# A change to a kernel

A Trainium2 kernel in raw Bass. Each change is traced through the code before it is run; then its result is given, and at the end why.

## The inputs

From the reference program:

~~~python
kernel_name = 'mk_adj_resnorm_d2_adj_r2_647bff'
_drawn_inputs = setup_inputs
def setup_inputs(seed: int=0):
    np.random.seed(seed)
    _w = jnp.asarray
    def _rec_inputs():
        import jax
        import jax.numpy as jnp
        _gk = jax.random.key(seed)
        x = -0.0002928 + 1 * jax.random.normal(jax.random.fold_in(_gk, 1), (2048, 512), jnp.float32)
        _w = (1.0 + jnp.arange(2048, dtype=jnp.float32)) ** (-0.5)
        _w = _w / _w.mean()
        _pij = jnp.clip(0.0078125 * _w[:, None] * _w[None, :], 0.0, 1.0)
        _a = jax.random.uniform(jax.random.fold_in(_gk, 2), (2048, 2048)) < _pij
        _af = _a.astype(jnp.float32)
        adj = _af
        return (x, adj)
    x, adj = _rec_inputs()
    def _L0_gnn_setup():
        import jax, jax.numpy as jnp
        import numpy as np
        N = 2048
        D_IN = 512
        H = 16
        DH = D_IN // H
        ALPHA = 0.2
        MASK_VAL = -65500.0
        key = jax.random.key(seed)
        ks = jax.random.split(key, 7)
        x = jax.random.normal(ks[0], (N, D_IN), dtype=jnp.float32)
        adj = jax.random.randint(ks[1], (N, N), 0, 2).astype(jnp.float32)
        s = 1.0 / np.sqrt(D_IN)
        W_seq = jax.random.normal(ks[2], (D_IN, D_IN), dtype=jnp.float32) * s
        a1 = jax.random.normal(ks[3], (DH,), dtype=jnp.float32) / np.sqrt(DH)
        a2 = jax.random.normal(ks[4], (DH,), dtype=jnp.float32) / np.sqrt(DH)
        W_out = jax.random.normal(ks[5], (D_IN, D_IN), dtype=jnp.float32) * s
        b_out = jax.random.normal(ks[6], (D_IN,), dtype=jnp.float32) * 0.01
        return {'x': x, 'adj': adj, 'W_seq': W_seq, 'a1': a1, 'a2': a2, 'W_out': W_out, 'b_out': b_out}
    _L0_gnn_all = _L0_gnn_setup()
    _L0_gnn_in = {k: v for k, v in _L0_gnn_all.items() if k in ('W_seq', 'a1', 'a2', 'W_out', 'b_out')}
    del _L0_gnn_all
    def _L1_gnn_setup():
        import jax, jax.numpy as jnp
        import numpy as np
        N = 4096
        D = 512
        def adjacent_mat(adj):
            adj = adj + jnp.eye(adj.shape[0], dtype=adj.dtype)
            deg = jnp.sum(adj, axis=1)
            dinv = jnp.where(deg > 0, deg ** (-0.5), 0.0).astype(adj.dtype)
            return dinv[:, None] * adj * dinv[None, :]
        key = jax.random.key(seed)
        k1, k2 = jax.random.split(key)
        x = jax.random.normal(k1, (N, D), dtype=jnp.float32)
        Coefficient2 = 1e-08 * jnp.ones((N, N), dtype=jnp.float32)
        A = jax.random.uniform(k2, (N, N), dtype=jnp.float32)
        return {'x': x, 'Coefficient2': Coefficient2, 'A': A}
    _L1_gnn_all = _L1_gnn_setup()
    _L1_gnn_in = {k: v for k, v in _L1_gnn_all.items() if k in ()}
    del _L1_gnn_all
    return {'x': x, 'adj': adj, 'L0_gnn_W_seq': _L0_gnn_in['W_seq'], 'L0_gnn_a1': _L0_gnn_in['a1'], 'L0_gnn_a2': _L0_gnn_in['a2'], 'L0_gnn_W_out': _L0_gnn_in['W_out'], 'L0_gnn_b_out': _L0_gnn_in['b_out']}
def setup_inputs(seed=0):
    import zlib
    import numpy as np
    out = dict(_drawn_inputs(seed))
    spreads = {}
    factors = {}
    for name, (base, spread) in spreads.items():
        noise = np.random.default_rng([zlib.crc32(name.encode()), seed]).standard_normal(out[name].shape)
        drawn = base * np.exp(spread * noise) if base else spread * noise
        out[name] = jnp.asarray(drawn.astype(out[name].dtype))
    for name, factor in factors.items():
        out[name] = (out[name] * factor).astype(out[name].dtype)
    return out
~~~

## The kernel

This version passes the check below. Parts that the changes do not touch are left out, as marked.

~~~python
import numpy as np
import concourse.bass as bass
from concourse import mybir
from contextlib import ExitStack
def gat_then_normalised_adjacency(nc, x, adj, w_seq, a1, a2, w_out, b_out, out, s1_rows, nonempty_row):
    f32, bf16, f16 = mybir.dt.float32, mybir.dt.bfloat16, mybir.dt.float16
    ALU, ACT, AX = mybir.AluOpType, mybir.ActivationFunctionType, mybir.AxisListType
    P = 128
    N, D = x.shape
    NT = N // P
    H = 16
    DH = D // H
    DV = DH + 1
    KC = D // P
# ... lines 15 to 17 left out
    SPLIT = 2.0 ** 11
    UNSPLIT = 1.0 / SPLIT
    TOP = 2.0 ** 14
    XS = 2.0 ** 9
    ZS = 2.0 ** 4
# ... lines 23 to 31 left out
    assert (2 * NV) % NZ == 0 and (2 * NT) % NG == 0
    ctx = ExitStack()
    with ctx:
        def sb(name, shape, dt):
            return ctx.enter_context(nc.sbuf_tensor(name, shape, dt))
        def sem(name):
            return ctx.enter_context(nc.semaphore(name))
        MT = sb("MT", [P, NT, N], bf16)
        SEQ = sb("SEQ", [P, NT, H, DV], f32)
        X1 = SEQ[:, :, :, :].rearrange("p t h d -> p t (h d)")
        RG = sb("RG", [P, 8192], f32)
# ... lines 43 to 45 left out
        RZ = sb("RZ", [P, 8192], f32)
# ... lines 47 to 56 left out
        hT, xr, vv, ee = wk[:, 0], wk[:, 1], wk[:, 2], wk[:, 3]
        wk2 = RZ[:, 6144:8192].rearrange("p (b u d) -> p b u d", b=2, u=2)
        rr, v2x = wk2[:, 0], wk2[:, 1]
        PNB = 2 * NT * 6 * DV
        RP = sb("RP", [P, 3 * NT * P], f32)
        assert PNB // 2 + NT * 5 * DV <= 3 * NT * P
        PN = RP[:, 0:PNB // 2].bitcast(f16).rearrange("p (u t c d) -> p u t c d", u=2, t=NT, c=6)
        o = PNB // 2
        T = RP[:, o:o + NT * 2 * DV].rearrange("p (t e d) -> p t e d", t=NT, e=2)
# ... lines 66 to 69 left out
        APN = RP[:, 0:2 * NT * P].rearrange("p (u t i) -> p u t i", u=2, t=NT)
        S2P = RP[:, 2 * NT * P:3 * NT * P].bitcast(bf16).rearrange("p (u t i) -> p u t i", u=2, t=NT)
        W5 = sb("W5", [P, 4, D], f32)
        WAtmp = W5[:, :, :].rearrange("p k (h d) -> p (k h) d", d=DH)
        BB = W5[:, 0, :]
        HC = W5[:, 2:4, :]
        s1T = W5[0:H, :, :].rearrange("p k d -> p (k d)")
# ... lines 77 to 86 stand in the diff
        red = sb("red", [P, 2, H], f32)
        KB = sb("KB", [P, 2, NT], f32)
        RS = sb("RS", [P, 2], f32)
        ROW = sb("ROW", [P, NT], f32)
        EMP = sb("EMP", [P, NT], f32)
        DINV = sb("DINV", [P, NT], f32)
        DSX = sb("DSX", [P, NT], f32)
        DSZ = sb("DSZ", [P, NT], f32)
        DSL = sb("DSL", [P, NT], f32)
        NEr = sb("NEr", [NT, P], bf16)
        RD = sb("RD", [P, NT], f32)
        AV = sb("AV", [P, 2, DH], f32)
        WA = sb("WA", [P, KC, 2 * H], f32)
        bst = sb("bst", [P, 2, 6], f32)
        mv = sb("mv", [P, 2, 2], f32)
        vps = sb("vps", [P, 2], f32)
        rstd = sb("rstd", [P, 2], f32)
        mhalf = sb("mhalf", [P, NT], f32)
        RMAX = bass.bass_isa.ReduceOp.max
        pb = [ctx.enter_context(nc.psum_tensor(f"bank{i}", [P, 512], f32)) for i in range(8)]
        consts = sem("consts")
# ... lines 108 to 113 left out
        wa_done = sem("wa_done")
        seq_ps = sem("seq_ps")
        s_ps = sem("s_ps")
        seq_sb = sem("seq_sb")
        s_sb = sem("s_sb")
        adjb_done = sem("adjb_done")
        mask_done = sem("mask_done")
        col_ps = sem("col_ps")
        mtA_ps = sem("mtA_ps")
        mtB_ps = sem("mtB_ps")
        mtA_sb = sem("mtA_sb")
        mtB_sb = sem("mtB_sb")
# ... lines 126 to 131 stand in the diff
        s1T_sb = sem("s1T_sb")
        s1_stored = sem("s1_stored")
        texp_in = sem("texp_in")
        texp_out = sem("texp_out")
        tabs_done = sem("tabs_done")
        ne_sb = sem("ne_sb")
        ne_stored = sem("ne_stored")
        ne_in = sem("ne_in")
# ... lines 140 to 153 left out
        deg_done = sem("deg_done")
        pow_done = sem("pow_done")
        row_done = sem("row_done")
        dscale = sem("dscale")
        wout_in = sem("wout_in")
        bb_in = sem("bb_in")
        xr_in = [sem(f"xr_in{u}") for u in range(2)]
# ... lines 161 to 168 stand in the diff
        v2x_done = sem("v2x_done")
        xh_done = sem("xh_done")
        xl_done = sem("xl_done")
        ap_in = [sem(f"ap_in{u}") for u in range(2)]
        s2_done = sem("s2_done")
        y_ps = sem("y_ps")
# ... lines 175 to 179 left out
        o2_ps = sem("o2_ps")
        ol_done = sem("ol_done")
        var2_done = sem("var2_done")
        rstd2_done = sem("rstd2_done")
        ov_done = sem("ov_done")
        out_ready = sem("out_ready")
        out_st = [sem(f"out_st{u}") for u in range(2)]
        class Steps:
            def __init__(self, s):
                self.s, self.n = s, 0
            def mark(self, ins):
                ins.then_inc(self.s, 1)
                self.n = self.n + 1
            def wait(self, eng):
                eng.wait_ge(self.s, self.n)
            def enter(self, i, start, per):
                self.base, self.start, self.per = self.n, start, per
                self.n = i * per + (self.base - start * per)
            def leave(self, end):
                self.n = self.base + (end - self.start) * self.per
        block = ctx.enter_context(nc.Block())
        DS = bass.ds
        def sums(b, n):
            return pb[b][:, 0:n * 4 * DV].rearrange("p (i e l d) -> p i e l d", i=n, e=2, l=2)
        @block.sync
        def _(sp):
            sp.dma_start(WS, w_seq.rearrange("(k p) d -> p k d", p=P)).then_inc(wseq_in, 16)
            for i, a in enumerate((a1, a2)):
                sp.dma_start(AV[:, i, :], a.rearrange("(o d) -> o d", o=1).broadcast_to([P, DH])).then_inc(a_in, 16)
            def load_x(t, u):
                sp.dma_start(xs[:, u, :], x[DS(t * P, P), :]).then_inc(x_in[u], 16)
            def load_adj(t, u):
                sp.dma_start(adj_f[:, u, :], adj[DS(t * P, P), :]).then_inc(adj_in[u], 16)
# ... lines 213 to 215 left out
            with sp.Fori(1, NT // 2) as p:
# ... lines 217 to 227 left out
            def load_s1(h, u):
                sp.dma_start(S1B[:, u, :], s1_rows[DS(h, 1), :].broadcast_to([P, N])).then_inc(s1b_in[u], 16)
# ... lines 230 to 233 left out
            sp.dma_start(NEB[:, :], nonempty_row.rearrange("(o n) -> o n", o=1).broadcast_to([P, N])).then_inc(ne_in, 16)
            with sp.Fori(1, H // 2) as p:
# ... lines 236 to 243 left out
            sp.dma_start(BB, b_out.rearrange("(o d) -> o d", o=1).broadcast_to([P, D])).then_inc(bb_in, 16)
            def load_xr(t, u):
                sp.dma_start(xr[:, u, :], x[DS(t * P, P), :]).then_inc(xr_in[u], 16)
            def load_ap(t, u):
                sp.dma_start(APN[:, u, :, :],
                             adj.rearrange("(t p) i -> p t i", p=P)[:, :, DS(t * P, P)]).then_inc(ap_in[u], 16)
# ... lines 250 to 256 left out
            with sp.Fori(1, NT // 2) as p:
                for u in range(2):
                    t = p * 2 + u
                    sp.wait_ge(var_done, t - 1)
                    load_xr(t, u)
            with sp.Fori(1, NT // 2) as p:
                for u in range(2):
                    t = p * 2 + u
                    sp.wait_ge(s2_done, t - 1)
                    load_ap(t, u)
            with sp.Fori(0, NT // 2) as p:
                for u in range(2):
                    t = p * 2 + u
                    sp.wait_ge(out_ready, t + 1)
                    sp.dma_start(out[DS(t * P, P), :], yw[:, u, :]).then_inc(out_st[u], 16)
            for u in range(2):
                sp.wait_ge(out_st[u], 16 * (NT // 2))
        @block.gpsimd
        def _(gp):
# ... lines 276 to 293 stand in the diff
                if not first:
                    gp.wait_ge(g_used, h * NT + (NG - NT))
                    gp.wait_ge(z_ready, h * NV - NV)
                    gp.wait_ge(g_ready, h * NT - NT)
                gp.tensor_copy(KB[:, u, :], S2[:, DS(h, 1), :].rearrange("p o t -> p (o t)")).then_inc(kb_ready, 1)
                seq_h = SEQ[:, :, DS(h, 1), :].rearrange("p t o d -> p t (o d)")
                for e, tab in enumerate((EE, FF)):
                    w = tab[:, DS(h, 1), :].rearrange("p o t -> p (o t)").unsqueeze(2).broadcast_to([P, NT, DV])
                    gp.tensor_tensor(V2[:, :, e, :], seq_h, w, ALU.mult).then_inc(v2_ready, 1)
            def combine(h, first=False):
                gp.wait_ge(bank_free, h * NB + 2 * NB)
                for e, tab in enumerate((AA, BBT)):
                    w = tab[:, DS(h, 1), :].rearrange("p o t -> p (o t)").unsqueeze(2).broadcast_to([P, NT, DV])
                    own.mark(gp.tensor_tensor(T[:, :, e, :], T[:, :, e, :], w, ALU.mult))
                own.wait(gp)
                if not first:
                    gp.wait_ge(hid_done, h)
                gp.tensor_tensor(ND[:, :, :], T[:, :, 0, :], T[:, :, 1, :], ALU.add).then_inc(comb_ready, 1)
# ... lines 312 to 317 stand in the diff
            with gp.Fori(1, H // 2 - 1) as p:
                own.enter(p, 1, own_per)
                for u in range(2):
                    prep(p * 2 + (u + 1), 1 - u)
                    combine(p * 2 + (u - 1))
                own.leave(H // 2 - 1)
            prep(H - 1, 1)
# ... lines 325 to 351 stand in the diff
                    last = mm(pb[4][:, 0:2 * H], xT[:, u, k * P:(k + 1) * P], WA[:, k, :], start=(k == 0), stop=(k == KC - 1))
                last.then_inc(s_ps, 1)
            def mask_tiles(t, u, banks_used=True):
                pe.wait_ge(adjb_done, t + 1)
                for j in range(NT):
                    last = mm(pb[7][:, j:j + 1], adj_b[:, u, j * P:(j + 1) * P], ones[:, 0:1], start=False, stop=True,
# ... lines 358 to 360 left out
                for half, (ps, evacuated, bank) in enumerate(((mtA_ps, mtA_sb, 5), (mtB_ps, mtB_sb, 6))):
                    if banks_used:
                        pe.wait_ge(evacuated, t)
                    bk = pb[bank][:, :].bitcast(bf16)
                    for jj in range(HALF):
                        j = half * HALF + jj
                        last = tr(bk[:, jj * P:(jj + 1) * P], mask_b[:, u, j * P:(j + 1) * P], idb[:, :])
                    last.then_inc(ps, 1)
# ... lines 369 to 376 stand in the diff
            x_transpose(2, 0)
            mask_tiles(1, 1)
            with pe.Fori(1, NT // 2 - 1) as p:
                for u in range(2):
                    t = p * 2 + u
                    seq_product(t, u)
                    x_transpose(t + 1, 1 - u)
                    mask_tiles(t, u)
            seq_product(NT - 2, 0)
            x_transpose(NT - 1, 1)
            mask_tiles(NT - 2, 0)
            seq_product(NT - 1, 1)
            mask_tiles(NT - 1, 1)
            pe.wait_ge(s_sb, NT)
            pe.wait_ge(seq_sb, NT)
            for t in range(NT):
                last = tr(pb[t // 4][0:H, (t % 4) * P:(t % 4 + 1) * P], S1[:, :, t], idf[:, :])
                if t % 4 == 3:
                    last.then_inc(s1T_ps, 1)
            tr(pb[4][0:NT, 0:P], EMP[:, :], idf[:, :]).then_inc(ne_ps, 1)
# ... lines 397 to 401 left out
            with pe.Fori(0, H // 2) as p:
                for u in range(2):
                    h = p * 2 + u
                    pe.wait_ge(pn_ready, h + 1)
                    for j in range(NT):
                        s = (u * NT + j) % NG
                        pe.wait_ge(g_ready, h * NT + (j + 1))
                        for i in range(NT):
# ... lines 410 to 412 left out
                            mm(pb[bank][:, c:c + 4 * DV], G[:, s, i * P:(i + 1) * P],
                               PN[:, u, j, 0:4, :].rearrange("p c d -> p (c d)"),
                               start=(j == 0 and i % IB == 0), stop=(j == NT - 1), skip_group_check=True)
                            last = mm(pb[bank][:, c + 2 * DV:c + 4 * DV], MT[:, j, i * P:(i + 1) * P],
# ... lines 417 to 420 left out
            pe.wait_ge(wout_in, 16)
            def hid_transpose(t, u):
                for k in range(KC):
                    last = tr(pb[u][:, k * P:(k + 1) * P], HC[:, u, k * P:(k + 1) * P], idf[:, :])
                last.then_inc(hT_ps, 1)
# ... lines 426 to 432 stand in the diff
            def hid_wait(t):
                pe.wait_ge(hc_done, t + 1)
            for t in range(2):
                hid_wait(t)
                hid_transpose(t, t)
# ... lines 438 to 441 left out
            with pe.Fori(1, NT // 2 - 1) as p:
# ... lines 443 to 450 left out
            def product(t, u, free, free_at, ready, moving, done, each=None):
                if free is not None:
                    pe.wait_ge(free, free_at)
                pe.wait_ge(ready, t + 1)
                for j in range(NT):
                    if each is not None:
                        pe.wait_ge(each, j + 1)
                    for l in range(2):
                        last = mm(pb[4 + 2 * u + l][:, :], S2P[:, u, j, :], moving[:, l, j, :],
                                  start=(j == 0), stop=(j == NT - 1))
                last.then_inc(done, 1)
            product(0, 0, bank_free, (H + 1) * NB, s2_done, XH, y_ps, each=xl_done)
            product(1, 1, None, 0, s2_done, XH, y_ps)
            with pe.Fori(1, NT // 2) as p:
                for u in range(2):
                    t = p * 2 + u
                    product(t, u, yv_done, t - 1, s2_done, XH, y_ps)
            product(0, 0, yv_done, NT - 1, pan_done, ZH, o2_ps, each=zl_done)
            product(1, 1, yv_done, NT, pan_done, ZH, o2_ps)
            with pe.Fori(1, NT // 2) as p:
                for u in range(2):
                    t = p * 2 + u
                    product(t, u, ov_done, t - 1, pan_done, ZH, o2_ps)
# ... lines 474 to 496 stand in the diff
            sc.wait_ge(texp_in, 1)
            A(FF, EE, ACT.Exp, scale=SLOPE).then_inc(act, 1)
            A(AA, AA, ACT.Exp, scale=1.0 - SLOPE).then_inc(act, 1)
            A(BBT, BBT, ACT.Exp, scale=SLOPE - 1.0).then_inc(act, 1)
            sc.wait_ge(act, 3)
            A(EE, EE, ACT.Exp).then_inc(texp_out, 1)
            def low_sums(h, first=False):
                sc.wait_ge(g_used, h * NT + (NT + NG))
                if not first:
                    sc.wait_ge(comb_ready, h)
                for b in range(NB):
                    n = min(IB, NT - b * IB)
                    A(T[:, b * IB:b * IB + n, :, :], sums(b, n)[:, :, :, 1, :], ACT.Copy, scale=UNSPLIT).then_inc(lo_out, 1)
            def high_operands(h, u):
                sc.wait_ge(v2_ready, h * 2 + 2)
                A(PN[:, u, :, 0:5:4, :], V2[:, :, :, :], ACT.Copy, scale=UNSPLIT).then_inc(hi_ready, 1)
            def att_head(h, u, lows=2, first=False, last=False):
                sc.wait_ge(s1b_in[u], (h - u) * 8 + 16)
                sc.wait_ge(kb_ready, h + 1)
                for j in range(NT):
                    if j in ACTZ:
                        n = ACTZ.index(j)
                        if n >= NZ:
                            sc.wait_ge(g_ready, h * NT + (ACTZ[n - NZ] + 1))
                        elif not first:
                            sc.wait_ge(g_ready, h * NT + (ACTZ[n - NZ] + 1 - NT))
                        A(Z[:, (u * NV + n) % NZ, :], S1B[:, u, :], ACT.Relu, bias=KB[:, u, j:j + 1], scale=-1.0).then_inc(z_ready, 1)
# ... lines 524 to 527 left out
            sc.wait_ge(mtA_ps, NT)
            sc.wait_ge(mtB_ps, NT)
# ... lines 530 to 532 left out
            with sc.Fori(1, H // 2 - 1) as p:
# ... lines 534 to 538 left out
            def move_hT(t, u, fresh=False):
                sc.wait_ge(hT_ps, t + 1)
                if not fresh:
                    sc.wait_ge(o_ps, t - 1)
                A(hT[:, u, :], pb[u][:, :], ACT.Copy).then_inc(hT_sb, 1)
            def copy_hid(t, u, fresh=False):
                if not fresh:
                    sc.wait_ge(hT_ps, t - 1)
# ... lines 547 to 554 stand in the diff
            sc.wait_ge(g_ready, H * NT)
            sc.wait_ge(hid_done, H)
            sc.wait_ge(g_used, H * NT + NG)
            copy_hid(0, 0, True)
            copy_hid(1, 1, True)
# ... lines 560 to 583 stand in the diff
                    sc.wait_ge(yv_done, t - 1)
                A(lw[:, u, :], pb[5 + 2 * u][:, :], ACT.Copy, scale=DSL[:, DS(t, 1)]).then_inc(yl_done, 1)
            def high_z(t, u):
                sc.wait_ge(yv_done, t + 1)
                A(ZH[:, 0, DS(t, 1), :].rearrange("p o d -> p (o d)"), yw[:, u, :], ACT.Copy, scale=UNSPLIT).then_inc(zh_done, 1)
            sc.wait_ge(xl_done, NT)
# ... lines 590 to 592 left out
            with sc.Fori(1, NT // 2) as p:
# ... lines 594 to 596 left out
            def low_o(t, u, free, free_at):
                sc.wait_ge(o2_ps, t + 1)
                sc.wait_ge(free, free_at)
                A(lw[:, u, :], pb[5 + 2 * u][:, :], ACT.Copy, scale=UNSPLIT / ZS).then_inc(ol_done, 1)
            for u in range(2):
                low_o(u, u, yv_done, NT)
            with sc.Fori(1, NT // 2) as p:
# ... lines 604 to 606 left out
        def _(ve):
# ... lines 608 to 611 left out
            ws_v = WS.rearrange("p k (h d) -> p (k h) d", d=DH)
            for i in range(2):
                own.mark(V.tensor_tensor(WAtmp, ws_v, AV[:, i, :].unsqueeze(1).broadcast_to([P, KC * H, DH]), ALU.mult))
                own.wait(ve)
                own.mark(V.tensor_reduce(WA[:, :, i * H:(i + 1) * H], WAtmp, AX.X, ALU.add))
                own.wait(ve)
            V.memset(KB[:, :, :], 0.0).then_inc(wa_done, 1)
            def move_xT(t, u, fresh=False):
                ve.wait_ge(xT_ps, t + 1)
                if not fresh:
                    ve.wait_ge(s_ps, t - 1)
                V.tensor_copy(xT[:, u, :], pb[u][:, :]).then_inc(xT_sb, 1)
            def prologue_tile(t, u, fresh=False, more=True, more_fresh=False):
                ve.wait_ge(adjb_done, t + 1)
                own.mark(V.tensor_scalar(EMP[:, DS(t, 1)], RS[:, u:u + 1], 0.0, None, ALU.is_equal))
                V.tensor_copy(ROW[:, DS(t, 1)], RS[:, u:u + 1]).then_inc(row_done, 1)
                own.wait(ve)
                if not fresh:
                    ve.wait_ge(mtB_ps, t - 1)
                V.tensor_scalar(mask_b[:, u, :], adj_b[:, u, :], EMP[:, DS(t, 1)], None, ALU.max).then_inc(mask_done, 1)
                ve.wait_ge(s_ps, t + 1)
                V.tensor_copy(TAB[:, 0:2, :, DS(t, 1)].rearrange("p e h o -> p e (h o)"),
# ... lines 634 to 639 stand in the diff
            move_xT(0, 0, True)
            prologue_tile(0, 0, fresh=True, more_fresh=True)
            prologue_tile(1, 1, fresh=True)
            with ve.Fori(1, NT // 2 - 1) as p:
                own.enter(p, 1, 2)
                for u in range(2):
                    prologue_tile(p * 2 + u, u)
# ... lines 647 to 655 stand in the diff
            V.tensor_scalar(NEr[:, :], pb[4][0:NT, 0:P], -1.0, 1.0, ALU.mult, ALU.add).then_inc(ne_sb, 1)
            ve.wait_ge(col_ps, NT)
            ve.wait_ge(row_done, NT)
            own.mark(V.tensor_tensor(ROW[:, :], pb[7][:, 0:NT], ROW[:, :], ALU.add))
            own.wait(ve)
            own.mark(V.tensor_scalar(ROW[:, :], ROW[:, :], 0.5, 1.0, ALU.mult, ALU.add))
            own.wait(ve)
            V.tensor_scalar(DINV[:, :], ROW[:, :], 1e-30, None, ALU.max).then_inc(deg_done, 1)
            ve.wait_ge(allred, 2)
            c2b = C2[:, :].unsqueeze(2).broadcast_to([P, H, NT])
            own.mark(V.tensor_scalar(VM[:, :], VM[:, :], 1e-30, None, ALU.max))
            own.mark(V.tensor_tensor(EE, S2, c2b, ALU.subtract))
            own.mark(V.tensor_tensor(AA, S1, c2b, ALU.add))
            own.wait(ve)
            own.mark(V.tensor_scalar(BBT, AA, 0.0, None, ALU.max))
            own.wait(ve)
            own.mark(V.tensor_scalar(AA, AA, 0.0, None, ALU.min))
            own.wait(ve)
            V.tensor_scalar(S2, S2, BIG, None, ALU.mult).then_inc(texp_in, 1)
            own.mark(V.tensor_copy(SEQ[:, :, :, DH], VM[:, :].unsqueeze(1).broadcast_to([P, NT, H])))
            own.mark(V.reciprocal(RV[:, :], VM[:, :]))
            own.wait(ve)
            own.mark(V.tensor_scalar(RV[:, :], RV[:, :], TOP * SPLIT, None, ALU.mult))
            own.wait(ve)
            rvb = RV[:, :].unsqueeze(2).broadcast_to([P, H, NT])
            ve.wait_ge(texp_out, 1)
            own.mark(V.tensor_tensor(EE, EE, rvb, ALU.mult))
# ... lines 683 to 695 stand in the diff
                own.mark(V.scalar_tensor_tensor(PN[:, u, :, 5, :], PN[:, u, :, 4, :], -SPLIT, V2[:, :, 1, :], ALU.mult, ALU.add))
                own.wait(ve)
                V.tensor_scalar(PN[:, u, :, 2:4, :].rearrange("p t c d -> p t (c d)"),
                                PN[:, u, :, 4:6, :].rearrange("p t c d -> p t (c d)"), -1.0, None, ALU.mult).then_inc(pn_ready, 1)
            def high_sums(h):
                for b in range(NB):
                    n = min(IB, NT - b * IB)
                    ve.wait_ge(lo_out, h * NB + (b + 1))
                    V.tensor_tensor(T[:, b * IB:b * IB + n, :, :], sums(b, n)[:, :, :, 0, :], T[:, b * IB:b * IB + n, :, :],
                                    ALU.add).then_inc(bank_free, 1)
            def hidden_head(h):
                ve.wait_ge(comb_ready, h + 1)
                own.mark(V.reciprocal(RD[:, :], ND[:, :, DH]))
                own.wait(ve)
                V.scalar_tensor_tensor(SEQ[:, :, DS(h, 1), 0:DH].rearrange("p t o d -> p t (o d)"), ND[:, :, 0:DH],
                                       VM[:, DS(h, 1)], RD[:, :].unsqueeze(2).broadcast_to([P, NT, DH]),
                                       ALU.mult, ALU.mult).then_inc(hid_done, 1)
            def att_head(h, u, first=False, last=False):
                ve.wait_ge(s1b_in[u], (h - u) * 8 + 16)
                ve.wait_ge(kb_ready, h + 1)
                for j in range(NT):
                    s = (u * NT + j) % NG
                    ve.wait_ge(g_used, h * NT + (j + 1))
                    if j in ACTZ:
                        n = ACTZ.index(j)
                        ve.wait_ge(z_ready, h * NV + (n + 1))
                        V.tensor_tensor(G[:, s, :], Z[:, (u * NV + n) % NZ, :], MT[:, j, :], ALU.min).then_inc(g_ready, 1)
                    else:
                        V.scalar_tensor_tensor(G[:, s, :], S1B[:, u, :], KB[:, u, j:j + 1], MT[:, j, :],
                                               ALU.is_lt, ALU.mult).then_inc(g_ready, 1)
                    if j == AT_SUMS and not first:
                        high_sums(h - 1)
                    if j == AT_LOW and not last:
                        low_operands(h + 1, 1 - u)
                    if j == AT_HID and not first:
                        hidden_head(h - 1)
            ve.wait_ge(adjb_done, NT)
            low_operands(0, 0)
# ... lines 734 to 739 stand in the diff
                    att_head(p * 2 + u, u)
                own.leave(H // 2 - 1)
            att_head(H - 2, 0)
            att_head(H - 1, 1, last=True)
            high_sums(H - 1)
            hidden_head(H - 1)
            ve.wait_ge(bb_in, 16)
            def norm_stats(src, u, done, between):
                own.mark(V.bn_stats(bst[:, u, :], src))
                own.wait(ve)
                between()
                own.mark(V.bn_aggr(mv[:, u, :], bst[:, u, :]))
                own.wait(ve)
# ... lines 753 to 771 stand in the diff
                ve.wait_ge(rstd_done, t + 1)
                ve.wait_ge(hc_done, t + 1)
                x1 = X1[:, DS(t, 1), 0:D].rearrange("p o d -> p (o d)")
                own.mark(V.tensor_scalar(x1, rr[:, u, :], mv[:, u, 0:1], rstd[:, u:u + 1], ALU.subtract, ALU.mult))
                own.wait(ve)
                V.tensor_scalar(v2x[:, u, :], x1, DSX[:, DS(t, 1)], None, ALU.mult).then_inc(v2x_done, 1)
            def first_layer(t, u, n=None):
                if n is None or n < NT:
                    add_bias(t, u)
                if n is None or 3 <= n:
                    low_x(t - 3, 1 - u)
                def before():
                    if n is None or 2 <= n < NT + 2:
                        normalise(t - 2, u)
                if n is None or 1 <= n <= NT:
                    elu_and_add(t - 1, 1 - u, before)
                else:
                    before()
            for t in range(4):
                first_layer(t, t % 2, t)
            with ve.Fori(2, NT // 2) as p:
                own.enter(p, 2, 12)
                for u in range(2):
                    first_layer(p * 2 + u, u)
                own.leave(NT // 2)
            for t in range(NT, NT + 3):
                first_layer(t, t % 2, t)
            def restore_and_add(t, u, fresh=False):
                mt = MT[:, :, DS(t * P, P)]
                own.mark(V.tensor_tensor(mt, mt, NEB[:, DS(t * P, P)].unsqueeze(1).broadcast_to([P, NT, P]), ALU.mult))
                own.wait(ve)
                ve.wait_ge(ap_in[u], (t - u) * 8 + 16)
                if not fresh:
                    ve.wait_ge(y_ps, t - 1)
# ... lines 806 to 812 stand in the diff
                    ve.wait_ge(zl_done, t - 1)
                V.scalar_tensor_tensor(yw[:, u, :], pb[4 + 2 * u][:, :], DSZ[:, DS(t, 1)], lw[:, u, :],
                                       ALU.mult, ALU.add).then_inc(yv_done, 1)
            def low_z(t, u):
                ve.wait_ge(zh_done, t + 1)
                zt = lambda l: ZH[:, l, DS(t, 1), :].rearrange("p o d -> p (o d)")
                V.scalar_tensor_tensor(zt(1), zt(0), -SPLIT, yw[:, u, :], ALU.mult, ALU.add).then_inc(zl_done, 1)
            def copy_panel(t, u, free, free_at):
# ... lines 821 to 827 stand in the diff
                low_z(t, t)
                restore_and_add(t + 2, t)
            with ve.Fori(1, NT // 2 - 1) as p:
                own.enter(p, 1, 4)
                for u in range(2):
# ... lines 833 to 835 left out
                    restore_and_add(t + 2, u)
# ... lines 837 to 843 left out
            def o_sum(t, u, between, fresh=False):
                ve.wait_ge(ol_done, t + 1)
                if not fresh:
                    ve.wait_ge(out_st[u], (t - u) * 8)
                own.mark(V.scalar_tensor_tensor(yw[:, u, :], pb[4 + 2 * u][:, :], 1.0 / ZS, lw[:, u, :], ALU.mult, ALU.add))
                own.wait(ve)
                V.tensor_tensor(yw[:, u, :], yw[:, u, :], X1[:, DS(t, 1), 0:D].rearrange("p o d -> p (o d)"), ALU.add).then_inc(ov_done, 1)
                ve.wait_ge(ov_done, t + 1)
                norm_stats(yw[:, u, :], u, var2_done, between)
            def o_norm(t, u):
                ve.wait_ge(rstd2_done, t + 1)
                V.tensor_scalar(yw[:, u, :], yw[:, u, :], mv[:, u, 0:1], rstd[:, u:u + 1], ALU.subtract, ALU.mult).then_inc(out_ready, 1)
# ... lines 856 to 858 left out
            with ve.Fori(1, NT // 2 - 1) as p:
                own.enter(p, 1, 6)
# ... lines 861 to 889 left out
~~~

## The check

Each version is built for the chip and then run in the instruction-level simulator with its race detector on. The run must end, and the outputs must be finite and agree with the reference within bounds. A version can fail by a data race, a semaphore race, a deadlock, NaN or inf, wrong values, a read of memory that it has not written, or a refusal by the build. The simulator fills memory that was never written with NaN and refuses most reads of bytes that still belong to an earlier tile. The race detector takes semaphore waits and drains, with what follows from them, as order. Queue order serves between TensorE's matmuls and transposes, except in the row-tile case below; on another engine it does not order a compute instruction's write after an earlier compute instruction's read, whatever the distance. It also counts as data races, when nothing orders them, two engines on one PSUM bank and 32-partition quadrant, reads included; two matmuls from different row tiles of one tiling mode into one bank and quadrant; and two Pool instructions in which different Q7 cores both read or both write the same 16 partitions, the cores being counted from each operand's start partition. A wait on an engine's compute instruction covers its earlier compute instructions. Most reads of SBUF or PSUM bytes last written under another tensor's name are refused, padding included.

## Change 1, to the kernel above

~~~diff
--- before.py
+++ after.py
@@ -77,10 +77,13 @@
         lw, yw = W5[:, 0:2, :], W5[:, 2:4, :]
         idf = sb("idf", [P, P], f32)
         idb = sb("idb", [P, P], bf16)
+        id2 = sb("id2", [P, P], bf16)
+        mone = sb("mone", [P, 1], f32)
         ones = sb("ones", [P, NT], bf16)
         NEB = sb("NEB", [P, N], bf16)
         TAB = sb("TAB", [P, 6, H, NT], f32)
         S1, S2, EE, FF, AA, BBT = (TAB[:, i] for i in range(6))
+        VMT = T[:, :, 0, 0:H]
         VM = sb("VM", [P, H], f32)
         C2 = sb("C2", [P, H], f32)
         RV = sb("RV", [P, H], f32)
@@ -126,6 +129,7 @@
         dve = sem("dve_step")
         pool = sem("pool_step")
         act = sem("act_step")
+        vm_done = sem("vm_done")
         red_done = sem("red_done")
         allred = sem("allred")
         s1T_ps = sem("s1T_ps")
@@ -161,8 +165,8 @@
         hT_ps = sem("hT_ps")
         hT_sb = sem("hT_sb")
         o_ps = sem("o_ps")
-        v_done = sem("v_done")
-        mn_done = sem("mn_done")
+        xm_done = sem("xm_done")
+        v_added = sem("v_added")
         ex_done = sem("ex_done")
         var_done = sem("var_done")
         rstd_done = sem("rstd_done")
@@ -276,18 +280,18 @@
             own = Steps(pool)
             own.mark(gp.memset(idf[:, :], 0.0))
             own.mark(gp.memset(idb[:, :], 0.0))
+            own.mark(gp.memset(id2[:, :], 0.0))
+            own.mark(gp.memset(mone[:, :], -1.0))
             gp.memset(ones[:, :], 1.0).then_inc(consts, 1)
             gp.memset(MT[:, 0, 0:P], 0.0).then_inc(consts, 1)
             gp.memset(mhalf[:, :], -0.5).then_inc(consts, 1)
             own.wait(gp)
-            for m in (idf, idb):
-                gp.affine_select(out=m[:, :], in_=m[:, :], compare_op=ALU.not_equal, fill=1.0, base=0,
+            for m, one in ((idf, 1.0), (idb, 1.0), (id2, 2.0)):
+                gp.affine_select(out=m[:, :], in_=m[:, :], compare_op=ALU.not_equal, fill=one, base=0,
                                  pattern=[[-1, P]], channel_multiplier=1).then_inc(consts, 1)
             gp.wait_ge(red_done, 2)
             gp.partition_all_reduce(VM[:, :], red[:, 0, :], P, RMAX).then_inc(allred, 1)
             gp.partition_all_reduce(C2[:, :], red[:, 1, :], P, RMAX).then_inc(allred, 1)
-            gp.wait_ge(deg_done, 1)
-            gp.tensor_tensor(DINV[:, :], DINV[:, :], mhalf[:, :], ALU.pow).then_inc(pow_done, 1)
             def prep(h, u, first=False):
                 if not (first and u == 0):
                     gp.wait_ge(pn_ready, h)
@@ -312,6 +316,8 @@
             gp.wait_ge(tabs_done, 1)
             prep(0, 0, True)
             prep(1, 1, True)
+            gp.wait_ge(deg_done, 1)
+            gp.tensor_tensor(DINV[:, :], DINV[:, :], mhalf[:, :], ALU.pow).then_inc(pow_done, 1)
             prep(2, 0)
             combine(0, True)
             own_per = 4
@@ -325,27 +331,48 @@
             combine(H - 3)
             combine(H - 2)
             combine(H - 1)
-            for ready, done in ((var_done, rstd_done), (var2_done, rstd2_done)):
-                with gp.Fori(0, NT // 2) as p:
-                    for u in range(2):
-                        gp.wait_ge(ready, p * 2 + (u + 1))
-                        gp.tensor_tensor(rstd[:, u:u + 1], vps[:, u:u + 1], mhalf[:, 0:1], ALU.pow).then_inc(done, 1)
+            def rstd_of(t, u, ready, done):
+                gp.wait_ge(ready, t + 1)
+                gp.tensor_tensor(rstd[:, u:u + 1], vps[:, u:u + 1], mhalf[:, 0:1], ALU.pow).then_inc(done, 1)
+            def x_minus_1(t, u):
+                gp.wait_ge(xr_in[u], (t - u) * 8 + 16)
+                gp.tensor_tensor(xr[:, u, :], xr[:, u, :], mone[:, :].broadcast_to([P, D]), ALU.add).then_inc(xm_done, 1)
+            x_minus_1(0, 0)
+            x_minus_1(1, 1)
+            gp.wait_ge(ne_in, 16)
+            own.mark(gp.tensor_tensor(MT[:, :, 0:P], MT[:, :, 0:P], NEB[:, 0:P].unsqueeze(1).broadcast_to([P, NT, P]), ALU.mult))
+            gp.wait_ge(ap_in[0], 16)
+            own.wait(gp)
+            own.mark(gp.tensor_tensor(S2P[:, 0, :, :], APN[:, 0, :, :], MT[:, :, 0:P], ALU.add))
+            own.wait(gp)
+            gp.tensor_tensor(S2P[:, 0, 0, :], S2P[:, 0, 0, :], id2[:, :], ALU.add).then_inc(s2_done, 1)
+            rstd_of(0, 0, var_done, rstd_done)
+            rstd_of(1, 1, var_done, rstd_done)
+            with gp.Fori(1, NT // 2) as p:
+                for u in range(2):
+                    x_minus_1(p * 2 + u, u)
+                    rstd_of(p * 2 + u, u, var_done, rstd_done)
+            with gp.Fori(0, NT // 2) as p:
+                for u in range(2):
+                    rstd_of(p * 2 + u, u, var2_done, rstd2_done)
         @block.tensor
         def _(pe):
             mm, tr = nc.tensor.matmul, nc.tensor.transpose
-            pe.wait_ge(consts, 5)
+            pe.wait_ge(consts, 6)
             def x_transpose(t, u):
                 pe.wait_ge(x_in[u], (t - u) * 8 + 16)
                 for k in range(KC):
                     last = tr(pb[u][:, k * P:(k + 1) * P], xs[:, u, k * P:(k + 1) * P], idf[:, :])
                 last.then_inc(xT_ps, 1)
-            def seq_product(t, u, bank_used=True, bank4_used=True):
+            def seq_product(t, u, bank_used=True, bank4_used=True, wa=False):
                 pe.wait_ge(xT_sb, t + 1)
                 if bank_used:
                     pe.wait_ge(seq_sb, t - 1)
                 for k in range(KC):
                     last = mm(pb[2 + u][:, :], xT[:, u, k * P:(k + 1) * P], WS[:, k, :], start=(k == 0), stop=(k == KC - 1))
                 last.then_inc(seq_ps, 1)
+                if wa:
+                    pe.wait_ge(wa_done, 1)
                 if bank4_used:
                     pe.wait_ge(s_sb, t)
                 for k in range(KC):
@@ -369,8 +396,7 @@
             mm(pb[7][:, 0:NT], MT[:, 0, 0:P], ones[:, :], start=True, stop=True, skip_group_check=True)
             x_transpose(0, 0)
             pe.wait_ge(wseq_in, 16)
-            pe.wait_ge(wa_done, 1)
-            seq_product(0, 0, False, False)
+            seq_product(0, 0, False, False, wa=True)
             x_transpose(1, 1)
             mask_tiles(0, 0, False)
             seq_product(1, 1, False)
@@ -426,7 +452,7 @@
             def out_product(t, u, bank_used=True):
                 pe.wait_ge(hT_sb, t + 1)
                 if bank_used:
-                    pe.wait_ge(mn_done, t - 1)
+                    pe.wait_ge(v_added, t - 1)
                 for k in range(KC):
                     last = mm(pb[2 + u][:, :], hT[:, u, k * P:(k + 1) * P], WO[:, k, :], start=(k == 0), stop=(k == KC - 1))
                 last.then_inc(o_ps, 1)
@@ -474,23 +500,27 @@
         @block.scalar
         def _(sc):
             A = nc.scalar.activation
-            def prologue_tile(t, u, fresh=False):
+            def cast_adj(t, u, fresh=False):
                 sc.wait_ge(adj_in[u], (t - u) * 8 + 16)
                 if not fresh:
                     sc.wait_ge(col_ps, t - 1)
                     sc.wait_ge(mask_done, t - 1)
                 A(adj_b[:, u, :], adj_f[:, u, :], ACT.Copy, accum_out=RS[:, u:u + 1]).then_inc(adjb_done, 1)
+            def evacuate(t, u):
                 sc.wait_ge(seq_ps, t + 1)
                 A(SEQ[:, DS(t, 1), :, 0:DH].rearrange("p o h d -> p (o h) d"),
                   pb[2 + u][:, :].rearrange("p (h d) -> p h d", d=DH), ACT.Copy).then_inc(seq_sb, 1)
                 sc.wait_ge(mtA_ps, t + 1)
                 A(MT[:, 0:HALF, DS(t * P, P)],
                   pb[5][:, :].bitcast(bf16).rearrange("p (j i) -> p j i", i=P), ACT.Copy).then_inc(mtA_sb, 1)
-            prologue_tile(0, 0, True)
-            prologue_tile(1, 1, True)
+            cast_adj(0, 0, True)
+            cast_adj(1, 1, True)
+            evacuate(0, 0)
             with sc.Fori(1, NT // 2) as p:
                 for u in range(2):
-                    prologue_tile(p * 2 + u, u)
+                    cast_adj(p * 2 + u, u)
+                    evacuate(p * 2 + (u - 1), 1 - u)
+            evacuate(NT - 1, 1)
             for k in range(KC):
                 sc.wait_ge(s1T_ps, k + 1)
                 A(s1T[:, k * 512:(k + 1) * 512], pb[k][0:H, :], ACT.Copy, scale=-BIG).then_inc(s1T_sb, 1)
@@ -547,8 +577,8 @@
                 A(HC[:, u, :].rearrange("p (h d) -> p h d", d=DH),
                   SEQ[:, DS(t, 1), :, 0:DH].rearrange("p o h d -> p (o h) d"), ACT.Copy).then_inc(hc_done, 1)
             def elu_exp(t, u):
-                sc.wait_ge(mn_done, t + 1)
-                A(ee[:, u, :], ee[:, u, :], ACT.Exp).then_inc(ex_done, 1)
+                sc.wait_ge(v_added, t + 1)
+                A(ee[:, u, :], vv[:, u, :], ACT.Exp).then_inc(ex_done, 1)
             def high_x(t, u):
                 sc.wait_ge(v2x_done, t + 1)
                 A(XH[:, 0, DS(t, 1), :].rearrange("p o d -> p (o d)"), v2x[:, u, :], ACT.Copy, scale=UNSPLIT).then_inc(xh_done, 1)
@@ -560,24 +590,22 @@
             move_hT(0, 0, True)
             copy_hid(2, 0)
             move_hT(1, 1, True)
+            def first_layer(t, u, n=None):
+                if n is None or n < NT - 1:
+                    move_hT(t + 1, 1 - u)
+                if n is None or n < NT - 2:
+                    copy_hid(t + 2, u)
+                if n is None or n < NT:
+                    elu_exp(t, u)
+                if n is None or n >= 2:
+                    high_x(t - 2, u)
             elu_exp(0, 0)
+            first_layer(1, 1, 1)
             with sc.Fori(1, NT // 2 - 1) as p:
                 for u in range(2):
-                    t = p * 2 + u
-                    copy_hid(t + 1, 1 - u)
-                    move_hT(t, u)
-                    elu_exp(t - 1, 1 - u)
-                    high_x(t - 2, u)
-            copy_hid(NT - 1, 1)
-            move_hT(NT - 2, 0)
-            elu_exp(NT - 3, 1)
-            high_x(NT - 4, 0)
-            move_hT(NT - 1, 1)
-            elu_exp(NT - 2, 0)
-            high_x(NT - 3, 1)
-            elu_exp(NT - 1, 1)
-            high_x(NT - 2, 0)
-            high_x(NT - 1, 1)
+                    first_layer(p * 2 + u, u)
+            for t in range(NT - 2, NT + 2):
+                first_layer(t, t % 2, t)
             def low_y(t, u, fresh=False):
                 sc.wait_ge(y_ps, t + 1)
                 if not fresh:
@@ -634,6 +662,10 @@
                               pb[4][:, 0:2 * H].rearrange("p (e h) -> p e h", e=2)).then_inc(s_sb, 1)
                 if more:
                     move_xT(t + 1, 1 - u, more_fresh)
+                ve.wait_ge(seq_sb, t + 1)
+                V.tensor_reduce(VMT[:, DS(t, 1), :].rearrange("p o h -> p (o h)"),
+                                SEQ[:, DS(t, 1), :, 0:DH].rearrange("p o h d -> p (o h) d"), AX.X, ALU.max,
+                                apply_absolute_value=True).then_inc(vm_done, 1)
                 ve.wait_ge(mtB_ps, t + 1)
                 V.tensor_copy(MT[:, HALF:NT, DS(t * P, P)],
                               pb[6][:, :].bitcast(bf16).rearrange("p (j i) -> p j i", i=P)).then_inc(mtB_sb, 1)
@@ -647,9 +679,8 @@
                 own.leave(NT // 2 - 1)
             prologue_tile(NT - 2, 0)
             prologue_tile(NT - 1, 1, more=False)
-            ve.wait_ge(seq_sb, NT)
-            V.tensor_reduce(red[:, 0, :], SEQ[:, :, :, 0:DH].rearrange("p t h d -> p h t d"), AX.XY, ALU.max,
-                            apply_absolute_value=True).then_inc(red_done, 1)
+            ve.wait_ge(vm_done, NT)
+            V.tensor_reduce(red[:, 0, :], VMT.rearrange("p t h -> p h t"), AX.X, ALU.max).then_inc(red_done, 1)
             ve.wait_ge(s_sb, NT)
             V.tensor_reduce(red[:, 1, :], S2, AX.X, ALU.max).then_inc(red_done, 1)
             ve.wait_ge(ne_ps, 1)
@@ -683,13 +714,6 @@
             own.mark(V.tensor_tensor(FF, FF, rvb, ALU.mult))
             own.wait(ve)
             V.memset(RD[:, :], 1.0).then_inc(tabs_done, 1)
-            ve.wait_ge(pow_done, 1)
-            own.mark(V.scalar_tensor_tensor(DINV[:, :], ROW[:, :], 0.0, DINV[:, :], ALU.is_gt, ALU.mult))
-            own.wait(ve)
-            V.tensor_scalar(DSX[:, :], DINV[:, :], XS * SPLIT, None, ALU.mult).then_inc(dscale, 1)
-            V.tensor_scalar(DSZ[:, :], DINV[:, :], 0.5 / XS * ZS * SPLIT, None, ALU.mult).then_inc(dscale, 1)
-            V.tensor_scalar(DSL[:, :], DINV[:, :], 0.5 / XS * ZS, None, ALU.mult).then_inc(dscale, 1)
-            ve.wait_ge(dscale, 3)
             def low_operands(h, u):
                 ve.wait_ge(hi_ready, h + 1)
                 own.mark(V.scalar_tensor_tensor(PN[:, u, :, 1, :], PN[:, u, :, 0, :], -SPLIT, V2[:, :, 0, :], ALU.mult, ALU.add))
@@ -734,6 +758,13 @@
             ve.sem_inc(bank_free, NB)
             att_head(0, 0, first=True)
             att_head(1, 1)
+            ve.wait_ge(pow_done, 1)
+            own.mark(V.scalar_tensor_tensor(DINV[:, :], ROW[:, :], 0.0, DINV[:, :], ALU.is_gt, ALU.mult))
+            own.wait(ve)
+            V.tensor_scalar(DSX[:, :], DINV[:, :], XS * SPLIT, None, ALU.mult).then_inc(dscale, 1)
+            V.tensor_scalar(DSZ[:, :], DINV[:, :], 0.5 / XS * ZS * SPLIT, None, ALU.mult).then_inc(dscale, 1)
+            V.tensor_scalar(DSL[:, :], DINV[:, :], 0.5 / XS * ZS, None, ALU.mult).then_inc(dscale, 1)
+            ve.wait_ge(dscale, 3)
             with ve.Fori(1, H // 2 - 1) as p:
                 own.enter(p, 1, 6)
                 for u in range(2):
@@ -753,19 +784,17 @@
                 V.tensor_scalar(vps[:, u:u + 1], mv[:, u, 1:2], EPS, None, ALU.add).then_inc(done, 1)
             def add_bias(t, u):
                 ve.wait_ge(o_ps, t + 1)
-                own.mark(V.tensor_tensor(vv[:, u, :], pb[2 + u][:, :], BB, ALU.add))
-                own.wait(ve)
-                V.tensor_scalar(ee[:, u, :], vv[:, u, :], 0.0, None, ALU.min).then_inc(mn_done, 1)
+                V.tensor_tensor(vv[:, u, :], pb[2 + u][:, :], BB, ALU.add).then_inc(v_added, 1)
             def low_x(t, u):
                 ve.wait_ge(xh_done, t + 1)
                 xt = lambda l: XH[:, l, DS(t, 1), :].rearrange("p o d -> p (o d)")
                 V.scalar_tensor_tensor(xt(1), xt(0), -SPLIT, v2x[:, u, :], ALU.mult, ALU.add).then_inc(xl_done, 1)
             def elu_and_add(t, u, between):
+                ve.wait_ge(xm_done, t + 1)
+                own.mark(V.scalar_tensor_tensor(rr[:, u, :], vv[:, u, :], 0.0, xr[:, u, :], ALU.max, ALU.add))
+                own.wait(ve)
                 ve.wait_ge(ex_done, t + 1)
-                own.mark(V.scalar_tensor_tensor(rr[:, u, :], vv[:, u, :], 0.0, ee[:, u, :], ALU.max, ALU.add))
-                own.wait(ve)
-                ve.wait_ge(xr_in[u], (t - u) * 8 + 16)
-                own.mark(V.scalar_tensor_tensor(rr[:, u, :], rr[:, u, :], -1.0, xr[:, u, :], ALU.add, ALU.add))
+                own.mark(V.scalar_tensor_tensor(rr[:, u, :], ee[:, u, :], 1.0, rr[:, u, :], ALU.min, ALU.add))
                 own.wait(ve)
                 norm_stats(rr[:, u, :], u, var_done, between)
             def normalise(t, u):
@@ -806,7 +835,7 @@
                 own.mark(V.tensor_tensor(S2P[:, u, :, :], APN[:, u, :, :], mt, ALU.add))
                 own.wait(ve)
                 diag = S2P[:, u, DS(t, 1), :].rearrange("p o i -> p (o i)")
-                V.scalar_tensor_tensor(diag, idb[:, :], 2.0, diag, ALU.mult, ALU.add).then_inc(s2_done, 1)
+                V.tensor_tensor(diag, diag, id2[:, :], ALU.add).then_inc(s2_done, 1)
             def z_sum(t, u, fresh=False):
                 ve.wait_ge(yl_done, t + 1)
                 if not fresh:
@@ -821,7 +850,6 @@
                 ve.wait_ge(free, free_at)
                 V.tensor_copy(S2P[:, u, :, :], MT[:, :, DS(t * P, P)]).then_inc(pan_done, 1)
             ve.wait_ge(ne_in, 16)
-            restore_and_add(0, 0, True)
             restore_and_add(1, 1, True)
             for t in range(2):
                 z_sum(t, t, True)
~~~

### Trace

1. The diff, hunk by hunk.
- Buffers: new `id2` (bf16) and `mone` (f32); `VMT = T[:, :, 0, 0:H]` is a view in RP.
- Semaphores: `vm_done` is new, and `v_done`/`mn_done` give way to `xm_done`/`v_added`.
- Pool setup: two more memsets and a third affine_select. The DINV pow moves behind `prep(1, 1)`.
- Pool tail: `x_minus_1` on xr, tile 0's MT restore, S2P build and diagonal, and a reordered rstd sequence.
- PE: `consts` wait 6; the `wa_done` wait goes between the two products; `out_product` waits on `v_added`.
- Scalar: prologue split into `cast_adj`/`evacuate`, exp reads vv, first-layer order is rewritten.
- Vector: a per-tile max into VMT, a final reduction from VMT, and the DINV scaling moved behind `att_head(1, 1)`. `add_bias` becomes one instruction and `elu_and_add` is reordered. The diagonal uses id2, and `restore_and_add(0, 0, True)` is gone.

2. Does `consts` reach 6? The increments come from ones, MT, mhalf, and three selects: 3 + 3 = 6. `pe.wait_ge(consts, 6)` is met only when all have fired. The memsets of id2 and mone are covered by `own.wait(gp)` before the selects. Vector's later read of id2 follows PE semaphores that come after this wait.

3. Is VMT written before it is read, and in the right shape? At tile t the reduce reads SEQ as [P,16,32] over X and writes 16 columns. With NT=16, `vm_done` reaches 16 before the second reduce reads `p t h -> p h t`. Its input is guarded by `seq_sb >= t+1`. T occupies RP columns 3168 to 4224; the printed RP views have no prologue user. The aliases in lines 66 to 69 are left out.

4. Can the split Scalar prologue stall? For t=2, `cast_adj` needs `col_ps >= 1` and `mask_done >= 1`. Tile 0's mask work needs only cast 0, and `evacuate(0, 0)` is already queued. `evacuate(1)` needs `seq_ps` 2 and `mtA_ps` 2. PE's `mask_tiles(1)` waits `mtA_sb >= 1`, given by evacuate 0. A middle trip, t=8: cast needs `mask_done` 7, whose Vector tile 6 follows tile 5 and its `seq_sb >= 6`, given by evacuate 5. That is queued before cast 8, since trip t=7 ran evacuate 6. The last, `evacuate(15)`, follows the loop. No cycle appears. The Vector prologue still has one own mark per tile, EMP, so `own.enter(p, 1, 2)` holds.

5. Does moving the pow make a cycle? Pool now waits `deg_done` after prep 1. Vector raises `deg_done` before the tables, so it is already on its way. Vector waits `pow_done` only after att_head 1. Within att_head 1 it needs prep 2, which Pool reaches right after the pow. The dscale increments are still three. The moved mark stands before the attention loop's `own.enter(p, 1, 6)`, so it only raises the base. Per head there are two marks in low_operands and one in hidden_head, 6 a trip.

6. Tile 0's MT write on Pool: are PE's reads over? `combine(H - 1)` waits `bank_free` at (H+1)*NB, which follows `lo_out`, which follows `g_used >= h*NT + (NT + NG)`. For h=15 that covers every attention matmul. The S2P write comes after `own.wait(gp)`, and that wait covers Pool's earlier ND add. Whether ND or V2 lies at columns 4096 to 5120, and what SP waits for before `ap_in[0]`, is left out.

7. Can tile 1's `s2_done` from Vector satisfy PE's wait for tile 0? Vector reaches `restore_and_add(1, 1, True)` only after normalise, which needs `rstd_done`. Pool issues `rstd_of(0...)` after its `s2_done`, and a wait on it covers the earlier instruction. The increments are therefore ordered.

8. First-layer data: vv[u] is rewritten by `add_bias(t+2)`. `elu_and_add(t)` ran in the preceding first_layer and waited `ex_done >= t+1`, so the exp's read is over. Vector's own vv read is covered by its `own.wait`. ee[u] is refilled only after `v_added` t+3, later than Vector's read of it. Value: max(v,0) + (x-1) + min(exp(v),1) equals the former sum. xr[u] reload waits `var_done >= t-1`, behind both users. On Pool, x_minus_1(2), which stands ahead of rstd_of(2), needs only earlier `var_done`. Nothing wrong here.

9. Own-step count in the Vector first layer: does it still match the loop constant? The loop reads `own.enter(p, 2, 12)` and is untouched. Old marks per `first_layer`: add_bias 1 (the vv add), elu_and_add 2, norm_stats 2 (`bn_stats`, `bn_aggr`), normalise 1 (x1). That is 6, or 12 for two u's, which agrees with 12. New marks: add_bias has no mark, because its one instruction does `.then_inc(v_added, 1)`. elu_and_add has 2, norm_stats 2, normalise 1, low_x 0. That is 5, or 10 per trip.

10. Run it. Let the step semaphore be B on entry, with `self.n = i * per + (base - start * per)`.
- p=2: n = 2*12 + B - 24 = B. Marks run B+1 to B+10 and every wait matches.
- p=3: n = 36 + B - 24 = B+12, while the semaphore is B+10. In elu_and_add for u=0 the first `own.mark` on rr raises it to B+11 and sets n to B+13. `own.wait(ve)` then waits for B+13.

Could another increment supply the missing two? The marks behind this wait are on the same Vector queue, and Pool uses its own `Steps(pool)`. The Vector Steps constructor is in a left-out line, but the declared `dve` semaphore is the step one, and no printed line of another engine increments it. The loop runs p=2 to 7, so trip 3 exists. Vector stops; Scalar, PE, Pool and SP then run dry waiting on `v2x_done`, `hc_done` and `var_done`.

11. Do the other counted loops have the same mismatch? The removed tile 0 restore was straight-line code. In `own.enter(p, 1, 4)`, restore_and_add keeps its two marks per call, 4 a trip; the diagonal add had no mark and has none now. Pool's `own_per = 4` covers two combines of 2 marks, and its new marks stand outside the loop.

12. Weighing: the one certain fault on every schedule is the stale 12 against 10 marks, met at the second trip of Vector's first-layer loop. A race through the unprinted RP aliases or SP waits is only possible. The forecast is that the run never ends: Vector waits for step B+13 while the semaphore stands at B+11.

Verdict before the run: it deadlocks (chance of passing: 3 in 100).

### Result

The version failed with a data race.

~~~text
RaceCondition: Single-core race (core 0)
READ(RZ) without proper synchronization with prior op WRITE(RZ) which is DVE instruction #572, but this READ is only synchronized with DVE instructions through #571.
Prior Instruction I-3864 : DVE TensorTensor wait:S[o_ps]>=1 out=[dt.float32@RZ_set+2048:[[8192, 128], [1, 512]]] in=[dt.float32@bank2_set:[[512, 128], [1, 512]], dt.float32@W5_set:[[2048, 128], [1, 512]]] op=AluOpType.add  update:S[v_added]++1
Current Instruction I-3868 : DVE TensorScalarPtr wait:S[xm_done]>=1 out=[dt.float32@RZ_set+6144:[[8192, 128], [1, 512]]] in=[dt.float32@RZ_set+2048:[[8192, 128], [1, 512]], 0, dt.float32@RZ_set+1024:[[8192, 128], [1, 512]]] op0=AluOpType.max reverse0=False op1=AluOpType.add reverse1=False apply_transpose=False is_tensor_scalar_addr=False is_scalar_tensor_tensor=True is_tensor_tensor_scan=False negate_second_output=False  update:S[dve_step]++1
~~~

## Trying a fix

The message names tile 0's `vv` add, DVE instruction #572 (I-3864), as the write into RZ, and the first `rr` instruction of `elu_and_add` (I-3868) as the read; that read is ordered only through #571. The change replaced the add's `own.mark` and `own.wait(ve)` by `.then_inc(v_added, 1)`, and put the `vv` read ahead of the `ex_done` wait, whose chain through Scalar had ordered it. `xm_done` comes from Pool and orders only `xr`. Step 8 missed this. The read needs `v_added >= t + 1`; placed in `elu_and_add`, it leaves `ex_done` late, as the change intends. The removed mark also leaves 5 marks per tile (2 + 2 + 1), so `own.enter(p, 2, 12)` must become 10, as steps 9 and 10 hold.

~~~diff
--- before.py
+++ after.py
@@ -791,4 +791,5 @@
                 V.scalar_tensor_tensor(xt(1), xt(0), -SPLIT, v2x[:, u, :], ALU.mult, ALU.add).then_inc(xl_done, 1)
             def elu_and_add(t, u, between):
+                ve.wait_ge(v_added, t + 1)
                 ve.wait_ge(xm_done, t + 1)
                 own.mark(V.scalar_tensor_tensor(rr[:, u, :], vv[:, u, :], 0.0, xr[:, u, :], ALU.max, ALU.add))
@@ -820,5 +821,5 @@
                 first_layer(t, t % 2, t)
             with ve.Fori(2, NT // 2) as p:
-                own.enter(p, 2, 12)
+                own.enter(p, 2, 10)
                 for u in range(2):
                     first_layer(p * 2 + u, u)
~~~

The new wait counts tile t's own add, which stands earlier on the same queue, so it cannot stall; the next tile's increment follows the counted ones on that engine. With 10 per trip, the step count at p=3 is B+10, which the semaphore has reached. What remains is a fault hidden behind this one: Scalar now runs `move_hT(2)` before `copy_hid(3)`, and the PE loop and SP's waits for the adjacency panels are left out. A pass is likely. Chance of passing: 80 in 100.

The patched version passed the check.

The pass confirms that the two hunks together suffice in the simulator; the patched version was not run on a chip, and no run tested either hunk alone. The run showed no further fault behind the two that were mended, so the risk named before it did not materialise. The patch cures the race. The new wait is needed only at tile 0, so "The read needs `v_added >= t + 1`" is too wide: from tile 1 on, `add_bias(t)` stands before `elu_and_add(t - 1)`, whose step waits already cover it. At tile 0 the patch gives up only an issue of the first `rr` instruction before its own add has completed. The wait could also stand in `add_bias`. "orders only `xr`" is too narrow: `xm_done` also covers Pool's earlier work, though no tile 0 `vv` write.

## Why change 1 failed

The race is decided by a rule that the check and this message give: Vector queue order does not stand in for a wait between a write and a later read of the same bytes. Before the change, `own.wait(ve)` in `add_bias` protected the read of `vv`.

The second fault's rule is that the `per` given to `own.enter` must equal the marks that one trip makes.

On a chip, the Trainium skill's VectorE page says that DRAIN does not make a same-engine read after write safe. It also reports that one intervening DVE op removed the measured staleness. Here `add_bias(1, 1)` lies between, and later tiles have ops between too. This race is therefore likely an objection of the checker only (not run on a chip).

The trace in hindsight. Step 8 is where the race was passed over. It closed `vv` with "Vector's own vv read is covered by its `own.wait`". That concerns overwriting after the read; whether the write had completed before the read was never asked. For tile 0, listing the waits between the write and the new first read leaves only `o_ps` for the next tile's product, from PE, and `xm_done`, from Pool; neither covers the write.

Step 12 then ranked wrongly: it called the count mismatch the one certain fault, although the race is met at tile 0, before the loop.

Steps 9 and 10 recount correctly. That hang was not run, because the race stopped the version first. The patched version removes the mismatch and its run ended.

To carry over. When a change removes a same-engine step wait or moves a cross-engine wait below a read, list for each later read on that engine the waits still ahead of it and check that one covers the write of those bytes. Do this before ranking a later loop fault as first.
